# A change to a kernel

A Trainium2 kernel in Tile. Each change is traced through the code before it is run; then its result is given, and at the end why.

## The inputs

From the reference program:

~~~python
kernel_name = 'mk_prb_d2_jaxref_r8_3d2618'
~~~

The reference program's inputs, by name, type and shape:

~~~text
L0_attn_x: float32 [16, 512, 128]
L0_attn_wq_w: float32 [128, 128]
L0_attn_wk_w: float32 [128, 128]
L0_attn_wv_w: float32 [128, 128]
L0_attn_q_norm_w: float32 [128]
L0_attn_k_norm_w: float32 [128]
L0_attn_alpha_w: float32 [1, 8192]
L0_attn_theta_w: float32 [1, 8192]
L0_attn_eta_w: float32 [1, 8192]
L0_attn_mem_w0: float32 [256, 128]
L0_attn_mem_w1: float32 [128, 256]
L0_attn_mem_ln_w: float32 [128]
L0_ffn_conv_w: float32 [128, 128, 3]
L0_ffn_conv_b: float32 [128]
L0_ffn_wqkv: float32 [384, 128]
L0_ffn_bqkv: float32 [384]
L0_ffn_wo: float32 [128, 128]
L0_ffn_bo: float32 [128]
L0_ffn_ln1_g: float32 [128]
L0_ffn_ln1_b: float32 [128]
L0_ffn_gate_w: float32 [128, 8]
L0_ffn_gate_b: float32 [8]
L0_ffn_w1: float32 [8, 128, 512]
L0_ffn_b1: float32 [8, 512]
L0_ffn_w2: float32 [8, 512, 128]
L0_ffn_b2: float32 [8, 128]
L0_ffn_ln2_g: float32 [128]
L0_ffn_ln2_b: float32 [128]
L1_attn_Wqkv_w: float32 [384, 128]
L1_attn_Wqkv_b: float32 [384]
L1_attn_conv_w: float32 [128, 128, 3]
L1_attn_conv_b: float32 [128]
L1_attn_out_w: float32 [128, 128]
L1_attn_out_b: float32 [128]
L1_ffn_gate_weight: float32 [32, 128]
L1_ffn_gate_up_proj: float32 [32, 192, 128]
L1_ffn_down_proj: float32 [32, 128, 96]
~~~

## The kernel

This version passes the check below. Parts that the changes do not touch are left out, as marked.

~~~python
from contextlib import ExitStack
import numpy as np
import concourse.bass as bass
import concourse.tile as tile
from concourse import mybir
from concourse._compat import with_exitstack
F32 = mybir.dt.float32
I32 = mybir.dt.int32
FR = mybir.dt.float32r
BF = mybir.dt.bfloat16
AF = mybir.ActivationFunctionType
ALU = mybir.AluOpType
AX = mybir.AxisListType
P = 128
B, S, D = 16, 512, 128
N = B * S
TB = S // P
CHUNK = 64
NC = S // CHUNK
INTER = 256
HEADS, DH = 16, 8
NG = 4
# ... lines 23 to 26 left out
NTILE = N // P
BASE_LR = 0.01
TURN = 2750
ARRAY = 860
SCALE = 1.0 / float(np.sqrt(DH))
BIG = 3.0e38
XW = D + EXP1
ROWSA = ["qn", "kn", "mln"]
ROWS0 = ["g1", "b1n", "bv0", "bo0"]
ROWSB = ["g2", "b2n", "bv1", "bo1"]
COLS = {"cb0": 0, "bq0": 1, "bk0": 2, "bq1": 3, "bk1": 4, "cb1": 5, "iota": 6, "fb": 7}
NCOLS = 7 + EXP0 * 4
CONST = {"ident": 128, "ones": 128}
CONST0 = {"selp": 128, "mjc": 64, "mc": 8, "w3": 192}
CONST1 = {"tri": 128, "caus": 512, "iotr": 128}
PA = {"wq": 128, "wk": 128, "wv": 128, "mem": 512, "w1T": 256}
PB = {"cw": 384, "wq": 128, "wk": 128, "wv": 128, "wo": 128}
PD = {"wq": 128, "wk": 128, "wv": 128, "cw": 384, "wo": 128, "gw": 32}
def offsets(table):
    out, at = {}, 0
    for name, width in table.items():
        out[name] = (at, at + width)
        at += width
    return out, at
class Pack:
    def __init__(self, t, table):
        self.t, (self.at, _) = t, offsets(table)
    def __call__(self, name):
        lo, hi = self.at[name]
        return self.t[:, lo:hi]
def bc(ap, axis, n):
    u = ap.unsqueeze(axis)
    shape = list(u.shape)
    shape[axis] = n
    return u.to_broadcast(shape)
@with_exitstack
def network(ctx: ExitStack, tc: tile.TileContext, a, out):
    nc = tc.nc
    PSUM = bass.MemoryType.PSUM
    const = ctx.enter_context(tc.tile_pool(name="const", bufs=1))
    dram = ctx.enter_context(tc.tile_pool(name="dram", bufs=1, space=bass.MemoryType.DRAM))
    sm = ctx.enter_context(tc.tile_pool(name="sm", bufs=4))
    acc = dram.tile([N + P, D], F32, name="acc")
    ao = dram.tile([B, P, TB, D], F32, name="ao")
    x1d = dram.tile([2, B, P, S], F32, name="x1d")
    xw = dram.tile([N, XW], F32, name="xw")
    xt = dram.tile([2, B, P, S], F32, name="xt")
    ctab = dram.tile([EXP1 * NTILE, P], F32, name="ctab")
    zrow = dram.tile([2, NH, S], F32, name="zrow")
    rowd = {
        n: [dram.tile([NT8, 2, 32, S], F32, name=f"{n}{i}") for i in range(3)]
        for n in ("rq0", "rk0", "rq1", "rk1", "r2")
    }
    topd = [dram.tile([TB * 16, P], F32, name=f"top{i}") for i in range(4)]
    acc_b = acc[0:N, :].rearrange("(b t p) d -> b p t d", t=TB, p=P)
# ... lines 82 to 85 left out
    def load(pool, name, shape):
        t = pool.tile(shape, F32, bufs=1, name="sb_" + name)
        nc.sync.dma_start(t, a[name])
        return t
    def load_rows(pool, name, names):
        t = pool.tile([P, len(names) * D], F32, bufs=1, name="sb_" + name)
        nc.sync.dma_start(t, a[name].partition_broadcast(P))
        return {n: t[:, i * D : (i + 1) * D] for i, n in enumerate(names)}
    C = Pack(load(const, "const", [P, sum(CONST.values())]), CONST)
# ... lines 95 to 98 left out
    gates0 = [const.tile([P, P], F32, name=f"pr{i}") for i in range(2)]
    for t in gates0:
        nc.gpsimd.memset(t, 0.0)
    nhalf = const.tile([P, 8], F32, name="nhalf")
    nc.gpsimd.memset(nhalf, -0.5)
    phalf = const.tile([P, 1], F32, name="phalf")
    nc.gpsimd.memset(phalf, 0.5)
    totT = const.tile([EXP1, NTILE], F32, name="totT")
    row = load_rows(const, "rowsC", ["gb"])
    def col(name, i=0):
        k = COLS[name] + i
        return cols[:, k : k + 1]
    pools, done, locks, clock, newest, cleared, held, read, cell = {}, {}, set(), [0], [None], [None], [0], [0], []
    lent = set()
    def mark(*m):
        done[m] = clock[0]
    def after(*marks, lag=0):
        while not all(m in done and clock[0] >= done[m] + lag for m in marks):
            yield
    def acquire(name):
        while name in locks:
            yield
        locks.add(name)
    def take(free, got):
        while not free:
            yield
        got.append(free.pop(0))
    def room():
        while held[0] >= pools["work"]:
            yield
    def hold(name):
        held[0] += 1
        return work(name)
    def drop():
        read[0] += 1
    def work(name):
        return pools["ps"].tile([P, 512], F32, tag="work", bufs=pools["work"], name=name)
    def toks(ap):
        return ap.rearrange("p (t d) -> p t d", d=P)
    def flat(ap):
        return ap.rearrange("p t d -> p (t d)")
    load_ns, look_ns, array_ns, at_ffn = [0.0], [0.0], [0.0], [-9]
    def mm(o, lhsT, rhs, start=True, stop=True):
        n = int(np.prod(rhs.shape[1:]))
        if lhsT.dtype == FR:
            load_ns[0] += 0.5 * (0.45 * n + 105)
        else:
            t = 0.42 * n if lhsT.shape[-1] == 32 and n >= P else 2 * max(0.834 * n, 110)
            load_ns[0] += t
            array_ns[0] += t
        nc.tensor.matmul(o, lhsT=lhsT, rhs=rhs, start=start, stop=stop)
    def fill():
        n = int((ARRAY - array_ns[0]) / 1.67) // P * P
        if clock[0] - at_ffn[0] > 2 and n > 0 and held[0] < pools["work"]:
            o = work("fill")
            nc.tensor.matmul(o[:, 0:n], lhsT=ident, rhs=cell[0][:, 0:n], start=True, stop=True)
        array_ns[0] = 0.0
    def rsqrt(dst, src, scale, eps, n):
        t = sm.tile([P, n], F32, tag="rs_t", name="rs_t")
        nc.gpsimd.tensor_scalar(t, src, scale, eps, ALU.mult, ALU.add)
        nc.gpsimd.tensor_tensor(dst, t, nhalf[:, :n], ALU.pow)
    def moments(src, out):
        st = sm.tile([P, TB, 6], F32, tag="ln_st", name="ln_st")
        mv = sm.tile([P, TB, 2], F32, tag="ln_mv", name="ln_mv")
        rs = sm.tile([P, TB], F32, tag="ln_rs", name="ln_rs")
        for t in range(TB):
            nc.vector.bn_stats(st[:, t, :], src[:, t, :])
            nc.vector.bn_aggr(mv[:, t, :], st[:, t, :])
            if t == 1:
                yield
        rsqrt(rs, mv[:, :, 1], 1.0, 1e-5, TB)
        out.append((mv, rs))
        yield
    def layernorm(dst, src, gain=None, shift=None, on=None):
# ... lines 173 to 175 left out
        for t in range(TB):
            (on or (nc.gpsimd,))[t % len(on or (0,))].tensor_scalar(
                dst[:, t, :], src[:, t, :], mv[:, t, 0:1], rs[:, t : t + 1], ALU.subtract, ALU.mult
            )
            if t % 2 == 1:
                yield
        if gain is not None:
            nc.gpsimd.tensor_tensor(dst, dst, bc(gain, 1, TB), ALU.mult)
            yield
            nc.gpsimd.tensor_tensor(dst, dst, bc(shift, 1, TB), ALU.add)
            yield
    def turn4(src, name="tp"):
        tp = work(name)
        for t in range(4):
            nc.tensor.transpose(tp[:, t * P : (t + 1) * P], src(t), ident)
        load_ns[0] += 600
        array_ns[0] += 600
        return tp
    def transpose_tokens(dst, src):
        nc.scalar.copy(dst, turn4(lambda t: src[:, t, :]))
    def rms_rows(dst, y, n, pool):
        ss = sm.tile([P, n], F32, tag="ss", name="ss")
        for t in range(n):
            sq = pool.tile([P, D], F32, tag="junk", name="sq")
            nc.scalar.activation(sq, y[:, t, :], AF.Square, accum_out=ss[:, t : t + 1])
        rsqrt(dst, ss, 1.0 / D, 1e-6, n)
    def ends(stage, name):
        yield from stage
        mark(*name)
    def idle(n):
        for _ in range(n):
            yield
    class Turns:
        def __init__(self, stages):
            self.stages, self.live, self.turn = stages, [], 0
        def run(self, until=None):
            while (self.stages or self.live) and (until is None or not until()):
                self.live += [x[1:] for x in self.stages if x[0] <= self.turn]
                self.stages = [x for x in self.stages if x[0] > self.turn]
                self.live.sort(key=lambda x: x[0])
                newest[0] = cleared[0] = None
                step = lambda x: next(x[1], StopIteration) is not StopIteration
                left = [x for x in self.live if x[0] == 0 and step(x)]
                with ExitStack() as behind:
                    if newest[0] is not None:
                        behind.enter_context(tc.issue_after(newest[0].ins))
                    left += [x for x in self.live if x[0] == 1 and step(x)]
                    if cleared[0] is not None:
                        behind.enter_context(tc.issue_after(cleared[0].ins))
                    left += [x for x in self.live if x[0] > 1 and step(x)]
# ... lines 226 to 233 left out
    def padded_values(pool, i):
        vp = pool.tile([P, TB, HEADS, 32], F32, bufs=1, name=f"vp{i}")
        return ready_values(vp)
    def ready_values(vp):
        nc.gpsimd.memset(vp, 0.0)
        for j in range(2):
            nc.gpsimd.memset(
                vp.rearrange("p t (b j) x -> p (t b) j x", j=2)[:, :, j, 16 * j + DH : 16 * j + DH + 1], 1.0
            )
        free_values.append(vp)
        yield
    def split_rows(p, bias, order, dst):
        yield from acquire("split")
        hi = att.tile([P, S], FR, tag="hi", bufs=1, name="hi")
        lo = att.tile([P, S], FR, tag="lo", bufs=1, name="lo")
        nc.scalar.activation(hi, p, AF.Identity, bias=bias)
        yield
        nc.vector.scalar_tensor_tensor(lo, p, bias, hi.bitcast(F32), ALU.add, ALU.subtract)
        drop()
        at = dst.rearrange("t r (d j) s -> j (t r d) s", j=4)
# ... lines 254 to 257 left out
    def project_values(w, bias, src, vp):
# ... lines 259 to 266 left out
        for j in range(2):
            nc.vector.tensor_tensor(
                v[:, :, :, j, 16 * j : 16 * j + DH], src[:, :, :, j, :], bc(b8[:, :, j, :], 1, TB), ALU.add
            )
        drop()
        yield
    def widths(causal):
        for i in range(TB):
            n = S if not causal else S - i * P
            per = {S: 1, 3 * P: 1, 2 * P: 2, P: 4}[n]
            for t in range(0, NH, per):
                yield i, n, per, t
    def rows_in(slot, c, src_q, src_k):
        q, kx, _ = slot
        for r in range(2):
            for dst, src in ((q, src_q), (kx, src_k)):
                nc.sync.dma_start(
                    dst[64 * r : 64 * r + 32, :, :].bitcast(F32),
                    src[NH * c : NH * c + NH, r].rearrange("t x s -> x t s"),
                )
            nc.sync.dma_start(q[64 * r + 32 : 64 * r + 34, :, :].bitcast(F32), zrow)
    def largest(slot, causal):
        q, k, at = slot
        yield from acquire("p1")
        nm = att.tile([P, TB, 2, NH], F32, tag="nm", bufs=2, name="nm")
        for i, n, per, t in widths(causal):
            qt = TB - 1 - i
            look_ns[0] = {S: 2050, 3 * P: 1800, 2 * P: 2450, P: 3000}[n] if causal else 1750
            s = pools["ps"].tile([P, 2, 512], F32, tag="p1", bufs=pools["p1"], name="s1")
            sv = s[:, :, 0 : per * n].rearrange("p r (i n) -> p r i n", i=per)
            for u in range(per):
                for r in range(2):
                    rr = slice(64 * r, 64 * r + 64)
                    mm(sv[:, r, u, :], q[rr, t + u, qt * P : (qt + 1) * P], k[rr, t + u, :n])
            if causal and per == 1:
                for r in range(2):
                    newest[0] = nc.vector.tensor_tensor_reduce(
                        out=sv[:, r, 0, :], in0=sv[:, r, 0, :], in1=row["caus"][:, S - n :], scale=1.0, scalar=-BIG,
                        op0=ALU.add, op1=ALU.max, accum_out=nm[:, qt, r, t : t + 1],
                    )
            else:
                if causal:
                    dg = sv[:, :, :, n - P : n]
                    nc.vector.tensor_tensor(dg, dg, bc(bc(row["caus"][:, S - P :], 1, per), 1, 2), ALU.add)
                newest[0] = nc.vector.tensor_reduce(nm[:, qt, :, t : t + per], sv, AX.X, ALU.max)
            yield
# ... lines 313 to 317 left out
        nc.vector.scalar_tensor_tensor(
            mp[:, :, :, 1, :].bitcast(FR), nm, -1.0, mp[:, :, :, 0, :], ALU.mult, ALU.subtract
        )
        yield
# ... lines 322 to 324 left out
        m = att.tile([TB * 16, P], FR, tag="m", bufs=1, name="m")
        nc.scalar.copy(m, tp[0 : TB * 16, 0:P])
        nc.sync.dma_start(at, m.bitcast(F32))
        at = at.rearrange("(a r i t) s -> r i t a s", r=2, i=2, t=NH)
# ... lines 329 to 332 left out
    def weighted(slot, vp, c, causal, cn, name):
# ... lines 334 to 338 left out
        def values(heads):
# ... lines 340 to 348 left out
            if kt == TB - 1 and t == NH - 1:
                cs = att.tile([P, S], F32, tag="cs", bufs=1, name="cs")
# ... lines 351 to 353 left out
        def tail(least):
            if not got and "ctx" not in locks:
                locks.add("ctx")
                got.append(pools["ps"].tile([P, 512], F32, tag="ctx", bufs=1, name="pc"))
            if got and len(old) >= least:
                locks.add("values")
                for _ in range(min(len(old) // 4, 2)):
                    values([old.pop(0) for _ in range(4)])
        for i, (kt, n, per, t) in enumerate(widths(causal)):
            while len(old) >= pools["heads"] and not got and "ctx" in locks:
                yield
            s = pools["ps"].tile([P, 2, 512], F32, tag="p2", bufs=pools["p2"], name="s2")
            sv = s[:, :, 0 : per * n].rearrange("p r (i n) -> p r i n", i=per)
            for u in range(per):
                for r in range(2):
                    rr = slice(64 * r, 64 * r + 64)
                    mm(sv[:, r, u, :], k[rr, t + u, kt * P : (kt + 1) * P], q[rr, t + u, S - n :])
            tail(pools["heads"])
            pool = pools["weights"][i % len(pools["weights"])]
            e = pool.tile([P, 2, 512], F32, tag="e", bufs=3, name="e")
# ... lines 374 to 381 left out
            for u in range(per):
                for r in range(2):
                    old.append((kt, n, t + u, r, ev[:, r, u, :]))
                    if pool is not att:
                        lent.add(id(old[-1]))
            yield
# ... lines 388 to 390 left out
    def summed(old, tail, last, c, cnv):
# ... lines 392 to 400 left out
        rec = sm.tile([P, TB * NG, 2], F32, tag="rec", name="rec")
        nc.vector.reciprocal(rec, tv[:, :, :, DH])
        nc.vector.tensor_tensor(cnv[:, :, c], tv[:, :, :, 0:DH], bc(rec, 3, DH), ALU.mult)
        drop()
        yield
    def conv(o, w, src):
        mm(o, w(1), src, stop=False)
        mm(o[:, 1:S], w(0), src[:, 0 : S - 1], start=False, stop=False)
        mm(o[:, 0 : S - 1], w(2), src[:, 1:S], start=False)
    credit, fetched = [0.0], {}
    def fetch1(w1, w2, e):
        w1[e] = ff.tile([P, DFF], F32, tag="ew1", bufs=2, name="ew1")
        nc.sync.dma_start(w1[e], a["ew1"][:, e, :])
    def fetch2(w1, w2, e):
        w2[e] = ff.tile([P, 4, D], F32, tag="ew2", bufs=2, name="ew2")
        nc.sync.dma_start(w2[e], a["ew2"][:, e])
    def fetch0(b):
        x1T = ff.tile([P, S], F32, tag="x1T", bufs=1, name="x1T")
        nc.sync.dma_start(x1T, x1d[1, b])
        fetched[b] = x1T, {}, {}
        fetch1(*fetched[b][1:], 0)
        fetch2(*fetched[b][1:], 0)
    def ffn(b):
        yield from after(("x1", b))
        ac = ff.tile([P, TB, D], F32, tag="x1", bufs=1, name="ac")
        nc.sync.dma_start(flat(ac), x1d[0, b])
        if b not in fetched:
            fetch0(b)
            yield from idle(3)
        x1T, w1, w2 = fetched.pop(b)
        padded = gates0[b % 2]
        pr = padded[:, 0 : TB * EXP0].rearrange("p (t e) -> p t e", e=EXP0)
        prT = ff.tile([P, P], F32, tag="y", bufs=2, name="prT")
        def gate():
# ... lines 435 to 439 left out
            mx = sm.tile([P, TB], F32, tag="mx", name="mx")
            nc.vector.tensor_tensor(pr, pgt, bc(row["gb"][:, 0:EXP0], 1, TB), ALU.add)
            drop()
            nc.vector.tensor_reduce(mx, pr, AX.X, ALU.max)
            nc.vector.tensor_tensor(pr, pr, bc(mx, 2, EXP0), ALU.subtract)
            yield
            nc.scalar.activation(pr, pr, AF.Exp)
            yield
            sp = sm.tile([P, TB], F32, tag="sp", name="sp")
            nc.vector.tensor_reduce(sp, pr, AX.X, ALU.add)
            nc.vector.reciprocal(sp, sp)
            nc.vector.tensor_tensor(pr, pr, bc(sp, 2, EXP0), ALU.mult)
            yield
            yield from room()
            ptp = work("ptp")
            nc.tensor.transpose(ptp[:, 0:P], padded, ident)
            nc.scalar.copy(prT, ptp[:, 0:P])
            yield from idle(2)
            yield from room()
            pb2 = work("pb2")
            mm(pb2, prT, eb2)
            y = ff.tile([P, TB, D], F32, tag="y", bufs=2, name="y")
# ... lines 462 to 465 left out
        def first(i):
            e, f = divmod(i, 4)
            if e + 1 < EXP0 and f < 2:
                (fetch1, fetch2)[f](w1, w2, e + 1)
            ph = work("phe")
            mm(ph, w1[e][:, f * P : (f + 1) * P], x1T)
            hs[i] = ff.tile([P, S], F32, tag="hTe", bufs=3, name="hTe")
            nc.scalar.activation(hs[i], ph, AF.Relu, bias=col("fb", i))
            if i == n - 1 and ("x1", b + 1) in done:
                fetch0(b + 1)
        def second(i):
# ... lines 477 to 485 left out
            if f == 3:
                y = ff.tile([P, TB, D], F32, tag="y", bufs=2, name="y")
# ... lines 488 to 495 left out
        gating, at = gate(), 0
        while at < len(units):
# ... lines 498 to 500 left out
            if pools["pairs"]:
                more = more // 2 * 2 if "values" not in locks or more > 3 else 0
            if credit[0] > -2000:
                more = max(more, int((look_ns[0] - load_ns[0] - 400) / 1000 + 0.7))
# ... lines 505 to 516 left out
    ORDERED = {mybir.EngineType.PE}
    NT = B // 2
    main = ExitStack()
    att = main.enter_context(tc.tile_pool(name="att", bufs=1))
    fa = main.enter_context(tc.tile_pool(name="fa", bufs=2))
    ff = main.enter_context(tc.tile_pool(name="ff", bufs=1))
    ps = main.enter_context(tc.tile_pool(name="psum", bufs=1, space=PSUM))
    pools.update(ps=ps, p1=1, p2=1, work=3, weights=[att], heads=4, pairs=True)
    Wt = Pack(load(fa, "pb", [P, sum(PB.values())]), PB)
    cell.append(Wt.t)
    row.update(load_rows(fa, "rows0", ROWS0))
    free_slots, free_values = [], []
    def score_slot(pool, i, on):
        q = pool.tile([P, NH, S], FR, bufs=1, name=f"qx{i}")
        k = pool.tile([P, NH, S], FR, bufs=1, name=f"kx{i}")
        return ready_slot((q, k, topd[i]), on)
    def ready_slot(slot, on):
        for t, value in zip(slot, (0.0, 1.0)):
            on.memset(t.bitcast(F32), value)
            yield
        free_slots.append(slot)
    fresh = [score_slot(att, i, (nc.gpsimd, nc.vector, nc.gpsimd)[i]) for i in range(3)]
    fresh += [padded_values(att, i) for i in range(2)]
    maxima = [att.tile([P, P], F32, bufs=1, name=f"mp{i}") for i in range(2)]
    for t in maxima:
        nc.gpsimd.memset(t, 0.0)
    th = const.tile([P, NT, NC], F32, name="th")
    gates = const.tile([P, 2, NC], F32, name="gates")
    beta = const.tile([P, NC], F32, name="beta")
    eta = gates[:, 1, :]
    main.enter_context(tc.manual_schedule(engines=ORDERED))
    def logistic(ap):
        nc.vector.tensor_scalar(ap, ap, 0.5, 0.5, ALU.mult, ALU.add)
    def norm0(p0):
        zero = p0.tile([P, D], F32, bufs=1, name="zero")
# ... lines 552 to 555 left out
        xnT = p0.tile([P, N], F32, bufs=1, name="xnT")
        live["xnT"] = xnT
        def one(b):
            xb = p0.tile([P, TB, D], F32, tag="xb", bufs=8, name="xb")
            with ExitStack() as first:
                if b < 4:
                    first.enter_context(tc.high_priority())
                nc.sync.dma_start(xb, x_b[b])
            yield from layernorm(xb, xb, on=(nc.vector,) if b < 4 else (nc.vector, nc.gpsimd))
            yield from room()
            transpose_tokens(xnT[:, b * S : (b + 1) * S], xb)
            nc.sync.dma_start(xt[0, b], xnT[:, b * S : (b + 1) * S])
            mark("xn", b)
            yield
        yield from side(*[one(b) for b in range(B)])
        x_bct = xnT.rearrange("p (bc t) -> p bc t", t=CHUNK)
        w3 = C0("w3").rearrange("p (t g) -> p t g", g=3)
        yield from room()
# ... lines 574 to 578 left out
        gT = p0.tile([3, P], F32, bufs=1, name="gT")
# ... lines 580 to 585 left out
        g3 = p0.tile([P, 3], F32, bufs=1, name="g3")
        nc.vector.tensor_copy(g3, pgt)
        gr = p0.tile([P, 80], F32, bufs=1, name="gr")
# ... lines 589 to 605 left out
    def silu_half(dst, lhs, w):
        yield from room()
        p = hold("pj")
        for t in range(4):
            mm(p[:, t * D : (t + 1) * D], lhs(t), w)
        nc.scalar.activation(dst, p, AF.Tanh)
        yield
        nc.vector.scalar_tensor_tensor(dst, dst, 1.0, p, ALU.add, ALU.mult)
        drop()
        yield
    def side(*parts):
        going, parts = [], list(parts)
        while parts or going:
            if parts:
                going.append(parts.pop(0))
            going = [g for g in going if next(g, StopIteration) is not StopIteration]
            yield
    def timed(*parts):
        parts, at = list(parts), 0
        while parts:
            parts = [(t, g) for t, g in parts if t > at or next(g, StopIteration) is not StopIteration]
            at += 1
            yield
    def scan(s1):
        A = Pack(load(s1, "pa", [P, sum(PA.values())]), PA)
        row.update(load_rows(s1, "rowsA", ROWSA))
        for n in ("wq", "wk", "wv"):
            nc.scalar.mul(A(n), A(n), 0.5)
        mem = A("mem")
        w1, w0T = mem[:, 0:INTER], mem[:, INTER:]
        w1T = A("w1T").rearrange("p (i o) -> p i o", o=D)
        ln = row["mln"]
        surp = s1.tile([P, 2 * INTER], F32, name="surp")
        nc.gpsimd.memset(surp, 0.0)
        sln = s1.tile([P, D], F32, name="sln")
        nc.gpsimd.memset(sln, 0.0)
        def tokens_of(c):
            xc = s1.tile([P, B, CHUNK], F32, tag="gy", name="xc")
            nc.sync.dma_start(xc, xt[0].rearrange("b p (c t) -> c p b t", t=CHUNK)[c])
            return xc.rearrange("p b t -> p (b t)")
        ks = {}
        def project(c):
            xc = tokens_of(c)
            yield from idle(3)
            k = s1.tile([P, NT, D], F32, tag="k", bufs=2, name="k")
            v = s1.tile([P, NT, D], F32, tag="v", bufs=2, name="v")
            def half(dst, w, q):
                return silu_half(
                    flat(dst[:, 4 * q : 4 * q + 4, :]),
                    lambda t: xc[:, (4 * q + t) * P : (4 * q + t + 1) * P], A(w),
                )
            yield from side(half(k, "wk", 0), half(k, "wk", 1), half(v, "wv", 0), half(v, "wv", 1))
            ks[c] = k, v
            mark("read", c)
            rk = sm.tile([P, NT], F32, tag="r_k", name="r_k")
            rms_rows(rk, k, NT, s1)
            yield
            nc.gpsimd.tensor_tensor(k, k, bc(row["kn"], 1, NT), ALU.mult)
            yield
            nc.gpsimd.tensor_tensor(k, k, bc(rk, 2, D), ALU.mult)
            yield
            nc.gpsimd.tensor_tensor(v, k, v, ALU.subtract)
            yield from idle(2)
            mark("keys", c)
        def step(c):
            yield from after(("keys", c))
            k, kv = ks.pop(c)
            eb = s1.tile([P, 2 * INTER + D], F32, tag="eb", name="eb")
            def before():
                yield from idle(4)
                for s_, m_, lo, hi in ((surp, mem, 0, 2 * INTER), (sln, ln, 2 * INTER, 2 * INTER + D)):
                    nc.gpsimd.tensor_scalar(s_, s_, eta[:, c : c + 1], None, ALU.mult)
                    yield
                    nc.gpsimd.tensor_scalar(eb[:, lo:hi], m_, beta[:, c : c + 1], None, ALU.mult)
                    yield
                    nc.gpsimd.tensor_tensor(eb[:, lo:hi], eb[:, lo:hi], s_, ALU.add)
                    yield
            kT = s1.tile([P, NT * P], F32, tag="kT", name="kT")
            h = s1.tile([P, NT, INTER], F32, tag="h", name="h")
            ds = s1.tile([P, NT, INTER], F32, tag="ds", name="ds")
            hT = [s1.tile([P, 2, S], F32, tag=f"hT{q}", name=f"hT{q}") for q in range(2)]
            ry = sm.tile([P, NT], F32, tag="r_y", name="r_y")
            tr = sm.tile([P, NT], F32, tag="tr", name="tr")
            m = sm.tile([P, NT], F32, tag="m", name="m")
            yh = s1.tile([P, NT, D], F32, tag="yh", name="yh")
            g, late = [None, None], {}
            def turned(dst, src, q):
                yield from room()
                nc.scalar.copy(dst[:, q * S : (q + 1) * S], turn4(src))
                yield
            def hidden(q):
                yield from room()
                pp = hold("pp").rearrange("p (t i) -> p t i", i=INTER)
                for t in range(2):
                    mm(pp[:, t, :], kT[:, (2 * q + t) * P : (2 * q + t + 1) * P], w0T)
                hq, dq = h[:, 2 * q : 2 * q + 2, :], ds[:, 2 * q : 2 * q + 2, :]
                sg = s1.tile([P, 2, INTER], F32, tag="sg", bufs=2, name="sg")
                nc.scalar.activation(sg, pp, AF.Tanh, scale=0.5)
                nc.scalar.activation(sg, sg, AF.Copy, scale=0.5, bias=0.5)
                yield
                nc.vector.tensor_tensor(hq, sg, pp, ALU.mult)
                drop()
                nc.gpsimd.tensor_tensor(dq, hq, sg, ALU.mult)
                nc.gpsimd.tensor_tensor(dq, sg, dq, ALU.subtract)
                nc.gpsimd.tensor_tensor(dq, dq, hq, ALU.add)
                yield
            def hidden_turned(q, i):
                yield from room()
                tp = turn4(lambda t: h[:, 4 * q + t, i * P : (i + 1) * P])
                nc.scalar.copy(hT[q][:, i, :], tp)
                yield
            def gradient(q):
                a4 = slice(4 * q, 4 * q + 4)
                yield from room()
                py = toks(work("py"))
                for t in range(4):
                    for i in range(2):
                        mm(
                            py[:, t, :], hT[q][:, i, t * P : (t + 1) * P], w1T[:, i, :], start=(i == 0), stop=(i == 1)
                        )
                yq = yh[:, a4, :]
                nc.scalar.copy(yq, py)
                rms_rows(ry[:, a4], yq, 4, s1)
                gt = s1.tile([P, 2, 4, D], F32, tag=f"hT{q}", name="gt")
                gq, tq = gt[:, 0], gt[:, 1]
                g[q] = gq
                yield from idle(3)
                nc.vector.tensor_tensor(yq, yq, bc(ry[:, a4], 2, D), ALU.mult)
                nc.gpsimd.tensor_tensor(tr[:, a4], ry[:, a4], th[:, a4, c], ALU.mult)
                yield
                nc.vector.tensor_tensor(gq, yq, bc(ln, 1, 4), ALU.mult)
                yield
                nc.vector.tensor_tensor(gq, gq, kv[:, a4, :], ALU.add)
                yield from after(("read", c + 1) if c + 1 < NC else ("read", c))
                if q == 0:
                    late["gy"] = s1.tile([P, NT, D], F32, tag="gy", name="gy")
                gy = late["gy"][:, a4, :]
                yield
                nc.vector.tensor_tensor(gy, gq, yq, ALU.mult)
                yield
                nc.vector.tensor_tensor(tq, gy, bc(ln, 1, 4), ALU.mult)
                yield
                nc.gpsimd.tensor_tensor(gy, gy, bc(th[:, a4, c], 2, D), ALU.mult)
                nc.vector.tensor_reduce(m[:, a4], tq, AX.X, ALU.add)
                nc.vector.tensor_scalar(m[:, a4], m[:, a4], -1.0 / D, None, ALU.mult)
                yield
                nc.vector.tensor_tensor(gq, gq, bc(ln, 1, 4), ALU.mult)
                yield
                nc.vector.tensor_tensor(tq, yq, bc(m[:, a4], 2, D), ALU.mult)
                nc.vector.tensor_tensor(gq, gq, tq, ALU.add)
                yield
# ... lines 757 to 760 left out
            def back(q):
                yield from room()
                pp = hold("pdh").rearrange("p (t i) -> p t i", i=INTER)
                for t in range(2):
                    mm(pp[:, t, :], dyT[:, (2 * q + t) * P : (2 * q + t + 1) * P], w1)
                dq = ds[:, 2 * q : 2 * q + 2, :]
                yield
                nc.vector.tensor_tensor(dq, dq, pp, ALU.mult)
                drop()
                yield
# ... lines 771 to 776 left out
            dyT = s1.tile([P, NT * P], F32, tag="kT", name="dyT")
# ... lines 778 to 783 left out
            for q in range(4):
                for t in range(4):
                    u = 4 * (q % 2) + t
                    lo, l, r = ((0, g[q % 2][:, t, :], h), (INTER, k[:, u, :], ds))[q // 2]
                    mm(pgr[:, lo : lo + INTER], l, r[:, u, :], start=(u == 0), stop=(u == NT - 1))
                yield
            yield from room()
            pln = work("pln")[:, 0:D]
            for t in range(NT):
                mm(pln, ones, gy[:, t, :], start=(t == 0), stop=(t == NT - 1))
            if c + 2 < NC:
                turns.stages.append((turns.turn, 3, project(c + 2)))
            n2 = sm.tile([P, 2], F32, tag="n2", name="n2")
            junk = s1.tile([P, 2 * INTER], F32, tag="sg", bufs=2, name="junk")
            nc.scalar.activation(junk, pgr, AF.Square, accum_out=n2[:, 0:1])
            nc.scalar.activation(junk[:, 0:D], pln, AF.Square, accum_out=n2[:, 1:2])
            gsb = s1.tile([P, 2 * INTER + D], F32, tag="kT", name="gsb")
# ... lines 801 to 804 left out
            n1 = sm.tile([P, 1], F32, tag="n1", name="n1")
# ... lines 806 to 810 left out
            cl = sm.tile([P, 1], F32, tag="cl", name="cl")
            nc.scalar.copy(cl, pn)
            nc.gpsimd.tensor_tensor(cl, cl, phalf, ALU.pow)
            nc.gpsimd.tensor_scalar(cl, cl, 1e-6, None, ALU.add)
            yield from idle(2)
            nc.vector.reciprocal(cl, cl)
            nc.vector.tensor_scalar(cl, cl, 1.0, -1.0, ALU.min, ALU.mult)
            whole, tail = slice(0, 2 * INTER), slice(2 * INTER, 2 * INTER + D)
            nc.vector.scalar_tensor_tensor(mem, gsb[:, whole], cl, eb[:, whole], ALU.mult, ALU.add)
            nc.vector.scalar_tensor_tensor(ln, gsb[:, tail], cl, eb[:, tail], ALU.mult, ALU.add)
            yield
            yield from room()
            nc.vector.scalar_tensor_tensor(surp, gsb[:, whole], cl, surp, ALU.mult, ALU.add)
            nc.vector.scalar_tensor_tensor(sln, gsb[:, tail], cl, sln, ALU.mult, ALU.add)
            pw = work("pw")[:, 0:INTER]
# ... lines 826 to 831 left out
        for c in range(NC):
            yield from step(c)
        def readout(b):
            xb = s1.tile([P, TB, D], F32, tag=("k", "v")[b % 2], bufs=2, name="xb")
            nc.sync.dma_start(xb, x_b[b])
            xT = s1.tile([P, S], F32, tag=("hT0", "kT")[b % 2], name="xTr")
            nc.sync.dma_start(xT, xt[0, b])
            yield from idle(2)
            q = s1.tile([P, TB, D], F32, tag=("yh", "eb", "gy")[b % 3], name="rq")
            yield from silu_half(flat(q), lambda t: xT[:, t * P : (t + 1) * P], A("wq"))
            rq = sm.tile([P, TB], F32, tag="r_q", name="r_q")
            rms_rows(rq, q, TB, s1)
            nc.gpsimd.tensor_tensor(q, q, bc(row["qn"], 1, TB), ALU.mult)
            nc.gpsimd.tensor_tensor(q, q, bc(rq, 2, D), ALU.mult)
            yield from idle(5)
            yield from room()
            qT = s1.tile([P, S], F32, tag="sg", bufs=2, name="qT")
            transpose_tokens(qT, q)
            yield from idle(1)
            hT = s1.tile([P, 2, S], F32, tag=("h", "ds")[b % 2], name="hTq")
            def hidden(i):
                yield from room()
                pp = hold("ppq")
                mm(pp, w0T[:, i * P : (i + 1) * P], qT)
                nc.scalar.activation(hT[:, i, :], pp, AF.Tanh, scale=0.5)
                nc.scalar.activation(hT[:, i, :], hT[:, i, :], AF.Copy, scale=0.5, bias=0.5)
                yield
                nc.vector.tensor_tensor(hT[:, i, :], hT[:, i, :], pp, ALU.mult)
                drop()
                yield
            yield from side(hidden(0), hidden(1))
            yield from room()
            py = toks(work("pyq"))
            for t in range(TB):
                for i in range(2):
                    mm(py[:, t, :], hT[:, i, t * P : (t + 1) * P], w1T[:, i, :], start=(i == 0), stop=(i == 1))
            ry = sm.tile([P, TB], F32, tag="r_yq", name="r_yq")
            y = s1.tile([P, TB, D], F32, tag=("h", "ds")[b % 2], name="yq")
            nc.scalar.copy(y, py)
            rms_rows(ry, y, TB, s1)
            yield from idle(3)
            nc.vector.tensor_tensor(y, y, bc(ry, 2, D), ALU.mult)
            nc.gpsimd.tensor_tensor(y, y, bc(ln, 1, TB), ALU.mult)
            nc.gpsimd.tensor_tensor(y, y, q, ALU.add)
            nc.gpsimd.tensor_tensor(y, y, xb, ALU.add)
            yield from idle(3)
            nc.sync.dma_start(acc_b[b], y)
            yield
        live, b = [], 0
        while live or b < B:
            if b < B:
                live.append(readout(b))
                b += 1
            for _ in range(6):
                live = [g for g in live if next(g, StopIteration) is not StopIteration]
                yield
    live = {}
    def front0(b):
        z = live[0, b] = {}
        yield from after(("xn", b))
        if b == 0:
            xT = live["xnT"][:, 0:S]
        else:
            xT = fa.tile([P, S], F32, tag="st", bufs=2, name="xT")
            nc.sync.dma_start(xT, xt[0, b])
            yield from idle(2)
        yield from room()
        pcv = work("pcv")
        conv(pcv, lambda j: Wt("cw")[:, j * P : (j + 1) * P], xT)
        xcT = z["xcT"] = fa.tile([P, S], F32, tag="xcT", bufs=3, name="xcT")
# ... lines 902 to 912 left out
        z["vp"], = got
        yield from project_values(Wt("wv"), row["bv0"], xcT, z["vp"])
        mark("vals", 0, b)
    def tops(layer, b, i, c):
        yield from after(("rows", layer, b, i))
        got, z = [], live[layer, b]
        yield from take(free_slots, got)
        z[i, c] = got[0]
        rows_in(got[0], c, z["r2"] if i else z["rq"], z["rk"])
        yield from idle(3)
        yield from largest(got[0], layer == 1)
        mark("tops", layer, b, i, c)
    def back(layer, b, i, c):
        yield from after(("tops", layer, b, i, c), lag=5)
        yield from after(("vals", layer, b))
        z = live[layer, b]
        if c == 0:
            z["cn"] = (l1 if layer else fa).tile([P, TB, D], F32, tag="cn", bufs=2, name="cn")
        yield from weighted(z[i, c], z["vp"], c, layer == 1, z["cn"], ("back", layer, b, i, c))
    def post0(b):
# ... lines 933 to 937 left out
        cT = fa.tile([P, S], F32, tag="st", bufs=2, name="cT")
        transpose_tokens(cT, cn)
        yield from idle(2)
        yield from room()
        po = toks(hold("po"))
        for t in range(TB):
            tk = slice(t * P, (t + 1) * P)
            mm(po[:, t, :], cT[:, tk], Wt("wo"), stop=False)
            mm(po[:, t, :], xcT[:, tk], ident, start=False)
        x1 = fa.tile([P, TB, D], F32, tag="x1", bufs=1, name="x1")
        yield
        nc.vector.tensor_tensor(x1, po, bc(row["bo0"], 1, TB), ALU.add)
        drop()
        yield
        yield from layernorm(x1, x1, row["g1"], row["b1n"])
        yield from idle(4)
        nc.sync.dma_start(x1d[0, b], flat(x1))
        yield from room()
        x1T = fa.tile([P, S], F32, tag="st", bufs=2, name="x1T")
# ... lines 957 to 960 left out
    def experts0():
        for b in range(B):
            yield from ffn(b)
    TA = 32
# ... lines 965 to 971 left out
    with tc.tile_pool(name="p0", bufs=1) as p0:
        turns.stages += [(t, 2, stage) for t, stage in zip((0, 8, 22, 2, 24), fresh)]
        stage = norm0(p0)
        turns.stages.append((0, 3, ends(stage, ("norm0",))))
        turns.run(until=lambda: ("norm0",) in done)
    with tc.tile_pool(name="scan", bufs=1) as s1:
        turns.stages.append((turns.turn, 3, ends(scan(s1), ("scan",))))
        turns.run(until=lambda: ("scan",) in done)
    l1 = main.enter_context(tc.tile_pool(name="l1", bufs=2))
    mw = main.enter_context(tc.tile_pool(name="mow", bufs=1))
    D1 = Pack(load(l1, "pd", [P, sum(PD.values())]), PD)
    C1 = Pack(load(l1, "const1", [P, sum(CONST1.values())]), CONST1)
    row.update(load_rows(l1, "rowsB", ROWSB), caus=C1("caus"), tri=C1("tri"))
    for _ in score_slot(l1, 3, nc.gpsimd):
        pass
    for _ in padded_values(l1, 2):
        pass
    pools["pairs"] = True
    def middle(mid, b):
        yield from after(("ffn", b))
        ac = mid.tile([P, TB, D], F32, tag="am", bufs=2, name="am")
        nc.sync.dma_start(flat(ac), x1d[0, b])
        xa = mid.tile([P, TB, D], F32, tag="st", bufs=4, name="xa")
        nc.sync.dma_start(xa, acc_b[b])
        x2 = mid.tile([P, TB, D], F32, tag="st", bufs=4, name="x2")
        yield from idle(2)
        yield from layernorm(x2, ac, row["g2"], row["b2n"])
        nc.gpsimd.tensor_tensor(x2, x2, xa, ALU.add)
        yield from idle(3)
        nc.sync.dma_start(acc_b[b], x2)
        xwt = mid.tile([P, TB, XW], F32, tag="xwt", bufs=1, name="xwt")
        xn2 = xwt[:, :, 0:D]
        yield from layernorm(xn2, x2)
        yield from idle(3)
        yield from room()
        xT = mid.tile([P, S], F32, tag="st", bufs=4, name="xT2")
        transpose_tokens(xT, xn2)
        nc.sync.dma_start(xt[1, b], xT)
        mark("x2", b)
        yield from idle(2)
        yield from room()
        prl = work("prl")[:, 0 : TB * EXP1].rearrange("p (t e) -> p t e", e=EXP1)
        for t in range(TB):
            mm(prl[:, t, :], xT[:, t * P : (t + 1) * P], D1("gw"))
        lg = sm.tile([P, TB, EXP1], F32, tag="lg", name="lg")
        nc.scalar.copy(lg, prl)
        yield
        t8 = sm.tile([P, TB, TOPK], F32, tag="t8", name="t8")
        lr = sm.tile([P, TB, EXP1], F32, tag="lr", name="lr")
# ... lines 1021 to 1026 left out
        nc.vector.tensor_tensor(lr, lr, lg, ALU.not_equal)
        nc.vector.tensor_tensor(lg, lg, bc(t8[:, :, 0], 2, EXP1), ALU.subtract)
        yield
        nc.scalar.activation(lg, lg, AF.Exp)
        yield from room()
        pct = work("pct")[:, 0:P]
        mm(pct, lr.rearrange("p t e -> p (t e)"), row["tri"])
        ct = mid.tile([P, P], F32, tag="st", bufs=4, name="ct")
        nc.scalar.copy(ct, pct)
# ... lines 1036 to 1041 left out
        sw = sm.tile([P, TB], F32, tag="sw", name="sw")
        nc.vector.tensor_reduce(sw, lg, AX.X, ALU.add)
        nc.vector.reciprocal(sw, sw)
        nc.vector.tensor_tensor(xwt[:, :, D:], lg, bc(sw, 2, EXP1), ALU.mult)
        nc.sync.dma_start(xw_b[b], xwt)
        mark("xw", b)
        yield
    def front1(b):
        yield from after(("x2", b))
        got = []
        yield from take(free_values, got)
        z = live[1, b] = {"vp": got[0]}
        xT = l1.tile([P, S], F32, tag="st", bufs=2, name="xT")
        nc.sync.dma_start(xT, xt[1, b])
        yield from idle(3)
        for n, order in (("q", (0, 0, 1, 1)), ("k", (0, 1, 0, 1))):
            yield from room()
# ... lines 1059 to 1062 left out
        mark("rows", 1, b, 0)
        yield from project_values(D1("wv"), row["bv1"], xT, z["vp"])
        mark("vals", 1, b)
    def between(b):
        yield from after(("back", 1, b, 0, 0), ("back", 1, b, 0, 1))
        z = live[1, b]
        yield from room()
        cT = l1.tile([P, S], F32, tag="st", bufs=2, name="cT")
        transpose_tokens(cT, z["cn"])
        yield from idle(2)
        yield from room()
        pq = hold("pq2")
        conv(pq, lambda j: D1("cw")[:, j * P : (j + 1) * P], cT)
        z["r2"] = rowd["r2"][b % 3]
        yield from split_rows(pq, col("cb1"), (0, 0, 1, 1), z["r2"])
        mark("rows", 1, b, 1)
    def last(b):
        yield from after(("back", 1, b, 1, 0), ("back", 1, b, 1, 1))
        z = live.pop((1, b))
        free_values.append(z["vp"])
        yield from room()
        cT = l1.tile([P, S], F32, tag="st", bufs=2, name="cT")
        transpose_tokens(cT, z["cn"])
        yield from idle(2)
        yield from room()
        po = toks(hold("po1"))
        for t in range(TB):
            mm(po[:, t, :], cT[:, t * P : (t + 1) * P], D1("wo"))
        yield
        xo = l1.tile([P, TB, D], F32, tag="st", bufs=2, name="xo")
        nc.vector.tensor_tensor(xo, po, bc(row["bo1"], 1, TB), ALU.add)
        drop()
        if ("counted",) in done:
            nc.sync.dma_start(ao[b], xo)
        else:
            x2 = l1.tile([P, TB, D], F32, tag="st", bufs=2, name="xs")
            nc.sync.dma_start(x2, acc_b[b])
            yield from idle(2)
            nc.gpsimd.tensor_tensor(x2, x2, xo, ALU.add)
            yield from idle(2)
            nc.sync.dma_start(acc_b[b], x2)
            whole.add(b)
        mark("ao", b)
        yield
    whole = set()
    istar = mw.tile([P, EXP1], F32, name="istar")
    base = mw.tile([P, EXP1], F32, name="base")
    tok = mw.tile([P, EXP1], F32, name="tok")
    def moe(mo):
        memE = load(mo, "mske", [EXP1, EXP1])
        cur = totT
        s_ = 1
        while s_ < NTILE:
            nxt = mo.tile([EXP1, NTILE], F32, tag=f"cum{s_}", bufs=1, name=f"cum{s_}")
            nc.vector.tensor_copy(nxt[:, 0:s_], cur[:, 0:s_])
            nc.vector.tensor_tensor(nxt[:, s_:], cur[:, s_:], cur[:, : NTILE - s_], ALU.add)
            cur, s_ = nxt, 2 * s_
        per = 512 // NTILE
        def places(u):
            es = slice(u * per, (u + 1) * per)
            bd = ff.tile([EXP1, per, NTILE], F32, tag="ew1", bufs=2, name="bd")
            nc.vector.tensor_tensor(bd, bc(cur, 1, per), bc(memE[:, es], 2, NTILE), ALU.mult)
            yield
            yield from room()
# ... lines 1127 to 1129 left out
            le = ff.tile([P, per, NTILE], F32, tag="ew2", bufs=2, name="le")
# ... lines 1131 to 1139 left out
        two = mo.tile([EXP1, 2 * NTILE], F32, tag="two", bufs=1, name="two")
        nc.vector.tensor_tensor(two[:, 0:NTILE], cur, totT, ALU.subtract)
        nc.vector.tensor_copy(two[:, NTILE:], cur)
        yield
# ... lines 1144 to 1146 left out
        cumT = mo.tile([P, EXP1], F32, tag="cumT", bufs=1, name="cumT")
        nc.scalar.copy(cumT, pcm)
        def counts(u):
            es = slice(4 * u, 4 * u + 4)
            ct = mo.tile([P, 4, P], F32, tag="ct", bufs=2, name="ct")
            for i in range(2):
                nc.sync.dma_start(ct[i * NTILE : (i + 1) * NTILE], ctab_v[es].rearrange("e i n -> i e n"))
            yield from idle(2)
            nc.scalar.mul(ct[NTILE:], ct[NTILE:], -1.0)
            ge = ff.tile([P, 4, P], F32, tag="hTe", bufs=3, name="ge")
            nc.vector.tensor_tensor(ge, bc(C1("iotr"), 1, 4), bc(cumT[:, es], 2, P), ALU.is_ge)
            yield from after(("placed", 4 * u // per))
            yield
# ... lines 1160 to 1164 left out
            for i in range(4):
                e = 4 * u + i
                lt = mo.tile([P, P], F32, tag="lt", name="lt")
# ... lines 1168 to 1176 left out
        )
        mark("counted")
        nc.vector.scalar_tensor_tensor(tok, istar, float(P), tok, ALU.mult, ALU.add)
        gidf = mo.tile([P, EXP1], F32, tag="gidf", bufs=1, name="gidf")
        nc.vector.tensor_scalar(gidf, tok, float(N - 1), None, ALU.min)
        gidx = mo.tile([P, EXP1], I32, tag="gidx", bufs=1, name="gidx")
        nc.vector.tensor_copy(gidx, gidf)
        inv = mo.tile([P, EXP1], F32, tag="inv", bufs=1, name="inv")
        nc.vector.tensor_scalar(inv, tok, float(N), col("iota"), ALU.is_ge, ALU.mult)
        nc.vector.scalar_tensor_tensor(inv, tok, float(N), inv, ALU.min, ALU.add)
        sidx = mo.tile([P, EXP1], I32, tag="sidx", bufs=1, name="sidx")
        nc.vector.tensor_copy(sidx, inv)
        yield
        def fetch(e2):
            es = slice(2 * e2, 2 * e2 + 2)
            gu = mo.tile([P, 2, 2 * FF1], F32, tag="gu", bufs=3, name="gu")
            nc.sync.dma_start(gu, a["gu"][:, es, :])
            dn = mo.tile([FF1, 2, D], F32, tag="dn", bufs=3, name="dn")
            nc.sync.dma_start(dn, a["dn"][:, es, :])
            xg = mo.tile([P, 2, XW], F32, tag="xg", bufs=3, name="xg")
# ... lines 1197 to 1205 left out
        def pair(e2, gu, dn, xg):
# ... lines 1207 to 1210 left out
            xgT = mo.tile([P, 2, P], F32, tag="xgT", name="xgT")
# ... lines 1212 to 1218 left out
            pgs = ff.tile([FF1, 2, 2, P], F32, tag="y", bufs=2, name="pgs")
            he = mo.tile([FF1, 2, P], F32, tag="he", name="he")
# ... lines 1221 to 1223 left out
            nc.vector.tensor_scalar(he, he, 0.5, 0.5, ALU.mult, ALU.add)
            nc.vector.tensor_tensor(he, he, pgs[:, 0], ALU.mult)
            nc.vector.tensor_tensor(he, he, pgs[:, 1], ALU.mult)
            yield
            yield
            yield from room()
            peo = toks(hold("peo")[:, 0 : 2 * D])
            eo = mo.tile([P, 2, D], F32, tag="eo", name="eo")
            for i in range(2):
                e = 2 * e2 + i
                mm(peo[:, i, :], he[:, i, :], dn[:, i, :])
            yield
            for i in range(2):
                e = 2 * e2 + i
                nc.vector.tensor_scalar(eo[:, i, :], peo[:, i, :], xg[:, i, D + e : D + e + 1], None, ALU.mult)
            drop()
            for i in range(2):
                e = 2 * e2 + i
                if i == 1:
                    yield
                nc.gpsimd.indirect_dma_start(
                    out=acc, out_offset=bass.IndirectOffsetOnAxis(ap=sidx[:, e : e + 1], axis=0),
                    in_=eo[:, i, :], in_offset=None,
                    bounds_check=N + P - 1, oob_is_err=True, compute_op=ALU.add,
                )
            yield
        ahead, going = [], [side(fetch(0), fetch(1))]
        yield from idle(2)
        at = e2 = 0
        while going or e2 < EXP1 // 2:
            if at >= 2 + 7 * e2 // 2 and e2 < EXP1 // 2:
                going.append(pair(e2, *ahead.pop(0)))
                if e2 + 2 < EXP1 // 2:
                    going.append(fetch(e2 + 2))
                e2 += 1
            going = [g for g in going if next(g, StopIteration) is not StopIteration]
            at += 1
            yield
        mark("moe")
    def total(b):
        yield from after(("moe",), ("ao", b))
        if b in whole:
            nc.sync.dma_start(out_b[b], acc_b[b])
            return
        x1 = ff.tile([P, TB, D], F32, tag="hTe", bufs=3, name="fin")
        nc.sync.dma_start(x1, acc_b[b])
        x2 = ff.tile([P, TB, D], F32, tag="hTe", bufs=3, name="fin2")
        nc.sync.dma_start(x2, ao[b])
        yield
        nc.gpsimd.tensor_tensor(x1, x1, x2, ALU.add)
        nc.sync.dma_start(out_b[b], x1)
        yield
    TBB, t0 = 44, 480
    def begun(b, i, c):
        early = 0 if b < B - 1 else 12 if i else 16 + 8 * c
        return t0 + b * TBB + 20 + 66 * i + 11 * c - early
    turns.stages += (
        [(t0 + b * TBB + 14, 4, front1(b)) for b in range(B)]
# ... lines 1282 to 1286 left out
    with tc.tile_pool(name="mid", bufs=1) as mid:
        turns.stages += [(t0 + b * TBB, 4, middle(mid, b)) for b in range(B)]
        pools.update(weights=[att, mid], heads=8)
        turns.run(until=lambda: ("xw", B - 1) in done)
        pools.update(weights=[att], heads=4)
        turns.run(until=lambda: not lent)
    with tc.tile_pool(name="mo", bufs=2) as mo:
        turns.stages.append((turns.turn, 3, moe(mo)))
# ... lines 1295 to 1297 left out
def head_of(t, r):
    return 4 * (2 * (t % 2) + r) + 2 * (t // 4) + (t % 4) // 2
ORDER = [DH * head_of(t, r) + d for t in range(NT8) for r in range(2) for d in range(DH)]
def layouts(i):
# ... lines 1302 to 1323 left out
    rows = {
        "qn": g0("q_norm_w"), "kn": g0("k_norm_w"), "mln": g0("mem_ln_w"),
        "g1": f0("ln1_g"), "b1n": f0("ln1_b"), "g2": f0("ln2_g"), "b2n": f0("ln2_b"),
        "bv0": f0("bqkv")[2 * D :], "bo0": f0("bo"),
# ... lines 1328 to 1382 left out
def kernel(**inputs):
# ... lines 1384 to 1387 left out
    for name, v in layouts(inputs).items():
        arrays[f"in_{name}"] = v
        args[name] = nc.dram_tensor(
            f"in_{name}", v.shape, mybir.dt.from_np(v.dtype), kind="ExternalInput"
        ).ap()
    out = nc.dram_tensor("out_0", (B, S, D), F32, kind="ExternalOutput").ap()
# ... lines 1394 to 1398 left out
~~~

## The check

Each version is built for the chip and then run in the instruction-level simulator with its race detector on. The run must end, and the outputs must be finite and agree with the reference within bounds. A version can fail by a data race, a semaphore race, a deadlock, NaN or inf, wrong values, a read of memory that it has not written, or a refusal by the build. The simulator fills memory that was never written with NaN and refuses most reads of bytes that still belong to an earlier tile. Tile gives a tile its slot at its first write; tiles of one tag take their slots in the order in which the code first writes them, while other ready work may be reordered; a deadlock over slots is found when the kernel is built.

## Change 1, to the kernel above

~~~diff
--- before.py
+++ after.py
@@ -660,12 +660,17 @@
             rk = sm.tile([P, NT], F32, tag="r_k", name="r_k")
             rms_rows(rk, k, NT, s1)
             yield
-            nc.gpsimd.tensor_tensor(k, k, bc(row["kn"], 1, NT), ALU.mult)
-            yield
-            nc.gpsimd.tensor_tensor(k, k, bc(rk, 2, D), ALU.mult)
-            yield
-            nc.gpsimd.tensor_tensor(v, k, v, ALU.subtract)
-            yield from idle(2)
+            halves = [slice(4 * q, 4 * q + 4) for q in range(2)]
+            for a4 in halves:
+                nc.gpsimd.tensor_tensor(k[:, a4, :], k[:, a4, :], bc(row["kn"], 1, 4), ALU.mult)
+                yield
+            for a4 in halves:
+                nc.gpsimd.tensor_tensor(k[:, a4, :], k[:, a4, :], bc(rk[:, a4], 2, D), ALU.mult)
+                yield
+            for a4 in halves:
+                nc.gpsimd.tensor_tensor(v[:, a4, :], k[:, a4, :], v[:, a4, :], ALU.subtract)
+                yield
+            yield
             mark("keys", c)
         def step(c):
             yield from after(("keys", c))
@@ -1080,9 +1085,14 @@
         yield from after(("back", 1, b, 1, 0), ("back", 1, b, 1, 1))
         z = live.pop((1, b))
         free_values.append(z["vp"])
+        early = ("counted",) not in done
         yield from room()
         cT = l1.tile([P, S], F32, tag="st", bufs=2, name="cT")
         transpose_tokens(cT, z["cn"])
+        if early:
+            x2 = l1.tile([P, TB, D], F32, tag="st", bufs=2, name="xs")
+            nc.sync.dma_start(x2, acc_b[b])
+            whole.add(b)
         yield from idle(2)
         yield from room()
         po = toks(hold("po1"))
@@ -1092,16 +1102,13 @@
         xo = l1.tile([P, TB, D], F32, tag="st", bufs=2, name="xo")
         nc.vector.tensor_tensor(xo, po, bc(row["bo1"], 1, TB), ALU.add)
         drop()
-        if ("counted",) in done:
+        if not early:
             nc.sync.dma_start(ao[b], xo)
         else:
-            x2 = l1.tile([P, TB, D], F32, tag="st", bufs=2, name="xs")
-            nc.sync.dma_start(x2, acc_b[b])
-            yield from idle(2)
+            yield
             nc.gpsimd.tensor_tensor(x2, x2, xo, ALU.add)
-            yield from idle(2)
+            yield from idle(4)
             nc.sync.dma_start(acc_b[b], x2)
-            whole.add(b)
         mark("ao", b)
         yield
     whole = set()
~~~

### Trace

1. The diff, hunk by hunk.
- Hunk 1, `project`: the three GpSimd ops on `k` and `v` (pool `s1`, tags "k" and "v", bufs=2, shape [128, 8, 128]) become six ops on halves `0:4` and `4:8`; they read `row["kn"]` and `rk[:, a4]`. Yields between the first of these ops and `mark("keys", c)` change from 4 to 7.
- Hunk 2, `last`: `early` is fixed at the top. If it is true, `x2` ("xs", pool `l1`, tag "st", bufs=2) is created and loaded from `acc_b[b]` right after `cT`, and `whole.add(b)` moves up.
- Hunk 3, `last`: the branch tests `early`; the creation and load of `x2` and an `idle(2)` are removed; the add `x2 += xo` follows one yield, and the store follows `idle(4)`.

2. Hunk 1, shapes. `NT = B // 2 = 8`, so the halves cover `0:4` and `4:8`, all of dimension 1. `bc(row["kn"], 1, 4)` turns [128, 128] into [128, 4, 128]. `bc(rk[:, a4], 2, D)` turns [128, 4] into [128, 4, 128]. Both match `k[:, a4, :]`. All operands lie in SBUF, which GpSimd may access.

3. Hunk 1, values and order. Per half the sequence is `k *= kn`, `k *= rk`, `v = k - v`, as before. `rk` is written in full by `rms_rows(rk, k, NT, s1)` before the first new op, and the Square reads of `k` come earlier in program order. Each op reads and writes the same partition, so no Q7 core reads another core's partitions; Tile supplies the semaphores. Consumers are held by `after(("keys", c))`, which now passes three turns later. `scan` ends later as a result, so the interleaving of other stages shifts; `run` is partly left out and that shift is not followed here. The arithmetic of this hunk is unchanged.

4. Is the early branch reached at all? `("counted",)` is marked inside `moe`, which is appended only after `turns.run(until=lambda: ("xw", B - 1) in done)`. `middle(mid, 15)` starts at turn 480 + 15·44 = 1140 at the earliest. For b = 0, `begun(0, 1, 1)` = 480 + 0 + 20 + 66 + 11 = 577. The lines that schedule `last` (1282 to 1286) are left out. By these numbers the second attention pass of batch 0 begins about 560 turns before the last `middle` can start, and `last(0)` waits only on `("back", 1, 0, 1, 0)` and `("back", 1, 0, 1, 1)`. `front1` also needs `free_values`, of which there are three, returned in `last`. So `early` is true for the first batches, b = 0 among them.

5. The tag "st" of `l1` in the passing code, two slots, branch not counted.
- `cT` first written by `transpose_tokens`: slot A. Its last reader is `mm(po[:, t, :], cT[:, t * P : (t + 1) * P], D1("wo"))`, t = 3.
- `xo` first written by `nc.vector.tensor_tensor(xo, po, ...)`: slot B. It depends on the matmuls, which finish with `cT`.
- `x2` first written by the DMA: it takes slot A, free since the matmuls ended.
- `x2 += xo` holds both slots, then B is released, then A after the store.
Two tiles are live at the add, and two slots suffice.

6. The same tag after the change, b = 0, first writes in code order: `cT`, `x2`, `xo`.
- `cT` takes slot A.
- `nc.sync.dma_start(x2, acc_b[b])` takes slot B. `x2` is held until `nc.sync.dma_start(acc_b[b], x2)`.
- The four matmuls read `cT`; slot A is released after t = 3.
- `xo` needs a slot. Does it wait on `x2`, which waits on `xo`? It can take slot A, since its own input `po` is complete only when `cT` has been read for the last time.
- `x2 += xo` runs with A and B.
Taken alone, `last` still fits in two slots, provided `xo` gets the slot that `cT` frees.

7. Other users of the tag in `l1`: `xT` in `front1` and `cT` in `between`. Suppose one of them, T, is first written between `x2` and `xo` in code order. That window spans `idle(2)`, `room()` and one `yield`, at least three turns. T takes slot A after the matmuls. `xo` then needs a slot: B is held until the add that reads `xo`, so only T's release can free one. T's release needs its readers to run.
- `between`'s `cT` is read by `conv(pq, ...)`, traced two or more turns after its write.
- `front1`'s `xT` is read by matmuls after `idle(3)`, over several turns, up to `project_values`.
These matmuls write "work" PSUM tiles (`pools["work"]` = 3). `po` is held until `xo` is written. Work tiles are first written in code order and PE is in `ORDERED`. With `po` stuck, two slots still rotate unless something before T's readers waits on `xo`'s write.

8. Does anything so wait? The Trainium skill, page "PSUM — Partial Sum Buffer", states that the VectorE queue is strict FIFO, but only PE is under `manual_schedule`, so Tile may place other ready vector work ahead of `xo`. A cycle further arises if T's writer precedes the `po` matmuls in need: `between`'s `cT` copy waits for slot A while holding a work tile "tp", and `room()` can delay `po1`; with `tp` stuck and other held tiles a work slot may still remain. If two such tiles T1, T2 enter, T2 waits only on T1. In the passing code the like window lay between `xo` and `x2`, which has no yield, so no T could enter; the change opens it. Also in the passing code, `x2` and `xo` held both slots only over the load of `x2` and the add.

9. Does a T fall in the window? Period 44: `front1(b)` starts at offset 14, but passes only after `("x2", b)` and `take(free_values, got)`. `last` begins with `free_values.append(z["vp"])`. A `front1` waiting in `take` resumes on that same or the next turn and at once writes `xT`, inside the window or just before `cT`. With three value tiles and a batch lasting well over 100 turns against a period of 44, such waiting is likely. Case `xT` after `x2`: `xT` lives through the q, k and v projections, whose `hold` tiles count against three slots on the tracer's belief (`drop()`) that `po` is free. Each holds until `split_rows` finishes on ScalarE and VectorE; two slots can serve them in turn. Case `xT` before `cT`: `xT` has A, `cT` has B, `x2` waits for B, then `xo` waits for `xT`, the same position. Interleaved PE work traced before `xT`'s last matmul must not depend on `xo`; `between`'s `cT`, written after `xo` in tag order, would: its `conv` sits in PE order and needs a slot behind `xo`. If that `conv`, or its "tp" plus `po` plus one more tile, precedes `project_values`, the cycle closes. The deciding turns depend on lines left out.

10. The moved read of `acc_b[b]`: `middle` wrote it before `mark("x2", b)`. With `early` fixed sooner, one batch may store `acc_b[b]` after `("counted",)`. Scatter-adds come about ten turns after `mark("counted")`: one `yield`, `idle(2)`, two turns of `fetch` alone and about five turns of `pair`; the store comes about nine turns after the load. A scatter traced between load and store would be overwritten, giving wrong values; this is possible for one batch only.

11. Weighing. Hunk 1 is clean. The main fault is the slot cycle of steps 7 to 9: `x2` pins one of two "st" slots until `xo` exists, and `xo` queues behind a long-lived `xT` with PE order fixed, over many batches. It would be found at build, ahead of the possible lost update of step 10. It is probable, not certain. The forecast is a deadlock.

Verdict before the run: it deadlocks (chance of passing: 36 in 100).

### Result

The version deadlocked.

~~~text
DeadlockException: Deadlock detected!
Tile x1T_18088 (needed by I-18089, InstDMACopy from kernel.py::419) is waiting for a slot of tag 'x1T' (without tag= or offset=, a tile's tag is its name) of pool 'ff' (bufs=1); all of that tag's slots are held by x1T_16621.
Tile ew1_17188 (needed by I-17189, InstDMACopy from kernel.py::413) is waiting for a slot of tag 'ew1' (without tag= or offset=, a tile's tag is its name) of pool 'ff' (bufs=2); all of that tag's slots are held by ew1_16741, ew1_16935.
Tile ac_18258 (needed by I-18259, InstDMACopy from kernel.py::426) is waiting for a slot of tag 'x1' of pool 'ff' (bufs=1); all of that tag's slots are held by ac_16720.
Tile am_20281 (needed by I-20282, InstDMACopy from kernel.py::998) is waiting for a slot of tag 'am' (without tag= or offset=, a tile's tag is its name) of pool 'mid' (bufs=2); all of that tag's slots are held by am_17587, am_18938.
Tile xo_16993 (needed by I-16994, InstTensorTensor from kernel.py::1103) is waiting for a slot of tag 'st' of pool 'l1' (bufs=2); all of that tag's slots are held by xT_16910, xs_16902.
Tile phe_17071 (needed by I-17072, InstMatmult from kernel.py::149) is waiting for a slot of tag 'work' of pool 'psum' (bufs=3); all of that tag's slots are held by pjk_17061, po1_16958, pye_17066.
Tile ew2_17225 (needed by I-17226, InstDMACopy from kernel.py::416) is waiting for a slot of tag 'ew2' (without tag= or offset=, a tile's tag is its name) of pool 'ff' (bufs=2); all of that tag's slots are held by ew2_16747, ew2_16975.
If the tiles on a line above must be live at the same time, raise bufs= for their tag or give some of them another tag.
  line 1401, in kernel: with tile.TileContext(nc) as tc:
~~~

## Trying a fix

Steps 7 and 9 found it: `xo_16993` waits on `xs_16902` and the later `xT_16910`, so `po1_16958` cannot drain before `phe_17071`. The early load set it off. `x2` must follow the `po` matmuls and take `po` directly; `l1` need not grow.

~~~diff
--- before.py
+++ after.py
@@ -1086,20 +1086,23 @@
         z = live.pop((1, b))
         free_values.append(z["vp"])
-        early = ("counted",) not in done
         yield from room()
         cT = l1.tile([P, S], F32, tag="st", bufs=2, name="cT")
         transpose_tokens(cT, z["cn"])
+        yield from idle(2)
+        yield from room()
+        po = toks(hold("po1"))
+        for t in range(TB):
+            mm(po[:, t, :], cT[:, t * P : (t + 1) * P], D1("wo"))
+        early = ("counted",) not in done
         if early:
             x2 = l1.tile([P, TB, D], F32, tag="st", bufs=2, name="xs")
             nc.sync.dma_start(x2, acc_b[b])
             whole.add(b)
-        yield from idle(2)
-        yield from room()
-        po = toks(hold("po1"))
-        for t in range(TB):
-            mm(po[:, t, :], cT[:, t * P : (t + 1) * P], D1("wo"))
-        yield
-        xo = l1.tile([P, TB, D], F32, tag="st", bufs=2, name="xo")
-        nc.vector.tensor_tensor(xo, po, bc(row["bo1"], 1, TB), ALU.add)
+        yield
+        if early:
+            nc.vector.tensor_tensor(x2, x2, po, ALU.add)
+        else:
+            xo = l1.tile([P, TB, D], F32, tag="st", bufs=2, name="xo")
+            nc.vector.tensor_tensor(xo, po, bc(row["bo1"], 1, TB), ALU.add)
         drop()
         if not early:
@@ -1107,5 +1110,5 @@
         else:
             yield
-            nc.gpsimd.tensor_tensor(x2, x2, xo, ALU.add)
+            nc.gpsimd.tensor_tensor(x2, x2, bc(row["bo1"], 1, TB), ALU.add)
             yield from idle(4)
             nc.sync.dma_start(acc_b[b], x2)
~~~

The early branch has no `xo`; `po` drains into `x2`, which precedes any later `xT` and can take the slot of `cT`. No tile is added. With `early` read at the load, six turns remain to the store, fewer than step 10's count to the scatter. The sum is only regrouped. The shifted turns of `project` remain the risk, with left-out lines deciding; a pass is likelier than not. Chance of passing: 77 in 100.

The patched version passed the check.

The run bears out that the wait for a slot of tag "st" was the fault. The patch cures it: in the code `x2` is first written after the `po` matmuls, and it takes `po` itself, so the early branch has no `xo` to wait; the patched version was not run on a chip. That `x2` "must follow the `po` matmuls" is stricter than the message asks: it offers another tag or more bufs, and an `x2` loaded early that took `po` itself would also leave no `xo` to wait. None of these was run, so the run does not tell whether the move of the load was needed. It gives up the place of the load ahead of those matmuls in the code, and `po` now waits for that load. The halves in `project` and the six-turn window passed along with it; neither was tested alone. No other printed place needs the same mend.

## Why change 1 failed

The rule comes from the check and the message: a first write needs a free slot of its tag, in code order, so a tile pinned early can starve the one that unpins it.

Before the change, `xo` came ahead of `x2` and could take `cT`'s slot once the matmuls had read it. That let `po` drain; a waiting `x2` held no PSUM tile.

On a chip. The build stops while the instructions are being ordered, so no program exists and nothing reaches a chip.

The trace in hindsight. Step 9 decided it with its case "`xT` after `x2`". It closed the cycle by a link that the message does not show, `between`'s `conv`; the reported one is the matmul into `phe`.

Step 9, "two slots can serve them in turn", is false here: `pjk` and `pye` hold both, and none is free. The lines that create these two tiles are left out; that they still hold their slots is read from the message alone. "Each holds until `split_rows` finishes" is false for v: `project_values` has its own `drop()`.

Steps 4 and 9 rested on left-out scheduling lines; the result settles that `early` is reached and that `xT` enters the window. The lost update of step 10 was never shown by a run; the patched version reads `early` at the load and keeps 1+1+4 = 6 turns to the store, with no `room()` between.

To carry over. When the first write of a tile is moved ahead of that of another tile under the same tag, count that tag's live tiles across every yield in between, other stages' tiles included. Then check whether the first write left waiting holds back the release of a tile whose slot it waits for, directly or, as here, through a slot of another tag that ordered PE work needs.
